# A change to a kernel

A Trainium2 kernel in Tile for eight cores. Each change is traced through the code before it is run; then its result is given, and at the end why.

## The inputs

From the reference program:

~~~python
kernel_name = 'mk_xattn_ffn_d1_seqx_r4_f7578e'
~~~

The reference program's inputs, by name, type and shape, before any split over the cores:

~~~text
x: bfloat16 [4, 512, 512]
ctx_2048: bfloat16 [4, 512, 512]
L0_ffn_Wg: bfloat16 [512, 4]
L0_ffn_bg: bfloat16 [4]
L0_ffn_W1: bfloat16 [4, 512, 2048]
L0_ffn_W2: bfloat16 [4, 2048, 512]
~~~

## The kernel

This version passes the check below. Lines that stand in the diff are not repeated here, as marked.

~~~python
import concourse.bass as bass
import concourse.tile as tile
from concourse import mybir
from concourse.libnrt import PhysicalAddress, get_dma_mask_from_physical, logical_to_physical_core_id
F32 = mybir.dt.float32
BF = mybir.dt.bfloat16
ALU = mybir.AluOpType
ACT = mybir.ActivationFunctionType
AX = mybir.AxisListType
GROUPS = [list(range(8))]
def input_shard_spec():
    rows = (("core_a", "core_b"), "hbm", None)
    return {
        "x": rows,
        "ctx_2048": rows,
        "L0_ffn_W1": (("core_a", "core_b"), None, None),
        "L0_ffn_W2": (("core_a", "core_b"), None, None),
    }
N_ENG = 8
def root_of(arm):
    first = arm.logical - arm.logical % 8
    phys = logical_to_physical_core_id(first, arm.node_id_4)
    pa = PhysicalAddress.from_phys(phys)
    mask, left = 0, get_dma_mask_from_physical(arm.pa.phys, phys)
    for e in reversed(range(16)):
        if (left >> e) & 1 and mask.bit_count() < N_ENG:
            mask |= 1 << e
    return pa, mask
def kernel(tc, ins, outs):
    nc = tc.nc
    x, ctx = ins["x"], ins["ctx_2048"]
    wg, bg, w1, w2 = ins["L0_ffn_Wg"], ins["L0_ffn_bg"], ins["L0_ffn_W1"], ins["L0_ffn_W2"]
    out = outs[0]
    V, S, G, T = nc.vector, nc.scalar, nc.gpsimd, nc.tensor
    pid = V.partition_id()
    pid_all = nc.partition_id()
    with tc.sbuf_pool(name="const", bufs=1) as cp, \
# ... lines 38 to 128 stand in the diff
                        hs = slice(64 * h, 64 * h + 64)
# ... lines 130 to 326 stand in the diff
                                           op0=ALU.mult, op1=ALU.add)
                    cand = wp.tile([128, 1], F32, name="cand")
                    V.scalar_tensor_tensor(out=cand[:], in0=cnt[:], scalar=step, in1=pre[:], op0=ALU.mult, op1=ALU.add)
                lo = wp.tile([128, 1], F32, name="lo")
                V.scalar_tensor_tensor(out=lo[:], in0=cnt[:], scalar=step, in1=lom[:], op0=ALU.mult, op1=ALU.add)
            xe = cp.tile([128, 17, 2], BF, name="xe")
            V.memset(xe[:, 16, :], 0.0)
            V.tensor_scalar(out=xe[:, 0:16, 0], in0=stk[:], scalar1=-2 * H, scalar2=lo[:], op0=ALU.add, op1=ALU.is_ge)
            V.scalar_tensor_tensor(out=xe[:, 0:16, 1], in0=stk[:], scalar=lo[:], in1=xe[:, 0:16, 0],
                                   op0=ALU.is_ge, op1=ALU.subtract)
            pp = ps.tile([128, 17, 2], F32, name="pp", tag="sm")
            T.matmul(pp[:], lhsT=tri[:], rhs=xe[:], start=True, stop=False)
# ... lines 339 to 345 stand in the diff
            V.scalar_tensor_tensor(out=u1[:], in0=pp[:, 0:16, 0], scalar=-1000.0, in1=xe[:, 0:16, 0], op0=ALU.add, op1=ALU.mult)
            u2 = wp.tile([128, 16], F32, name="u2")
            V.scalar_tensor_tensor(out=u2[:], in0=pp[:, 0:16, 1], scalar=ngt[:], in1=xe[:, 0:16, 1], op0=ALU.add, op1=ALU.mult)
            mine = cp.tile([128, 16], F32, name="mine")
            V.scalar_tensor_tensor(out=mine[:], in0=u1[:], scalar=744.0, in1=u2[:], op0=ALU.add, op1=ALU.add)
            slb = cp.tile([128, 16], BF, name="slb")
            V.tensor_scalar(out=slb[:], in0=mine[:], scalar1=256.0, scalar2=None, op0=ALU.min)
            n3 = cc.remote_dma_broadcast_einops(slall[:], slb[:], remote_sem=cc.sems[2], repeat="R p f -> S p R f")
            cc.wait_inc(cc.sems[2], n3, acquire=[slall[:]])
        oh = cp.tile([128, 16, 256], BF, name="oh")
        for c in range(16):
            V.tensor_scalar(out=oh[:, c, :], in0=iotaH[:], scalar1=mine[:, c:c + 1], scalar2=None, op0=ALU.is_equal)
        xs = cp.tile([128, 4, 256], BF, name="xs")
        dp = [pb.tile([128, 2, 512], F32, name=f"dp{i}", tag="big") for i in range(2)]
        for c in range(16):
            for d in range(4):
                T.matmul(dp[d // 2][:, d % 2, 0:256], lhsT=xall[:, c // 2, c % 2, 128 * d:128 * d + 128], rhs=oh[:, c, :],
                         start=(c == 0), stop=(c == 15))
        V.tensor_copy(out=xs[:, 0:2, :], in_=dp[0][:, :, 0:256])
        S.copy(out=xs[:, 2:4, :], in_=dp[1][:, :, 0:256])
        slo = wp.tile([128, 4, 2], BF, name="slo")
        V.tensor_copy(out=slo[:], in_=slall[:].rearrange("p (e h) c -> p e h c", h=2)[:, :, 0, bass.ds(pid * 2, 2)])
        pbf = wp.tile([128, 4, 2], BF, name="pbf")
        V.tensor_scalar(out=pbf[:], in0=s8s[:].rearrange("p t e -> p e t"), scalar1=-8.0, scalar2=None, op0=ALU.add)
        srow = cp.tile([128, 4, 256], BF, name="srow")
        prow = cp.tile([128, 4, 256], BF, name="prow")
        for src, dst in ((slo, srow), (pbf, prow)):
            bp = pb.tile([128, 2, 512], F32, name="bp", tag="big")
            bv = bp[:].rearrange("p a (b c) -> p (a b) c", b=2)
            for e in range(4):
                for t in range(2):
                    T.matmul(bv[:, e, 128 * t:128 * t + 128], lhsT=src[:, e, t:t + 1].broadcast_to([128, 128]), rhs=idb[:],
                             start=True, stop=True)
            V.tensor_copy(out=dst[:], in_=bv)
        comb = cp.tile([128, 16, 256], BF, name="comb")
        for c in range(16):
            e, k = c // 4, c % 4
            V.scalar_tensor_tensor(out=comb[:, c, :], in0=srow[:, e, :], scalar=iotap[:, k:k + 1], in1=prow[:, e, :],
                                   op0=ALU.is_equal, op1=ALU.mult)
        hT = cp.tile([128, 16, 256], BF, name="hT")
        for g in range(8):
            hp = ps.tile([128, 2, 256], F32, name="hp", tag="sm")
            for i in range(2):
                ht = 128 * (2 * g + i)
                for k in range(4):
                    T.matmul(hp[:, i, :], lhsT=w1s[:, k, ht:ht + 128], rhs=xs[:, k, :], start=(k == 0), stop=(k == 3))
            S.activation(out=hT[:, 2 * g:2 * g + 2, :], in_=hp[:], func=ACT.Gelu)
        ov2 = out[:, :, :].flatten().rearrange("(r t p d) -> p r t d", r=8, t=2, p=128)
        yh = [cp.tile([128, 2, 256], BF, name=f"y{h}") for h in range(2)]
        yall = [cp.tile([128, 8, 2, 256], BF, name=f"yall{h}") for h in range(2)]
        fo = [cp.tile([128, 256], BF, name=f"fo{i}") for i in range(4)]
        oall = [cp.tile([128, 8, 256], BF, name=f"oall{i}") for i in range(4)]
        with tc.collective(replica_groups=GROUPS, sems=6,
                           shared_outs=[yall[0][:], yall[1][:]] + [o[:] for o in oall]) as cc:
            for h in range(2):
                yp = ps.tile([128, 2, 256], F32, name="yp", tag="sm")
                for s in range(2):
                    for k in range(16):
                        T.matmul(yp[:, s, :], lhsT=hT[:, k, 128 * s:128 * s + 128],
                                 rhs=w2s[:, k, 256 * h:256 * h + 256], start=(k == 0), stop=(k == 15))
                V.tensor_copy(out=yh[h][:], in_=yp[:])
                n = cc.remote_dma_broadcast_einops(yall[h][:], yh[h][:], remote_sem=cc.sems[h], repeat="R p t f -> S p R t f")
                cc.wait_inc(cc.sems[h], n, acquire=[yall[h][:]])
            for h in range(2):
                for t in range(2):
                    op = ps.tile([128, 256], F32, name="op", tag="sm")
                    for c in range(16):
                        T.matmul(op[:], lhsT=comb[:, c, 128 * t:128 * t + 128], rhs=yall[h][:, c // 2, c % 2, :],
                                 start=(c == 0), stop=(c == 15))
                    V.tensor_tensor(out=fo[2 * h + t][:], in0=op[:], in1=x1[:, t, 256 * h:256 * h + 256], op=ALU.add)
# ... lines 416 to 429 stand in the diff
~~~

## The check

Each version is built for the chip and then run in the instruction-level simulator with its race detector on. The run must end, and the outputs must be finite and agree with the reference within bounds. A version can fail by a data race, a semaphore race, a deadlock, NaN or inf, wrong values, a read of memory that it has not written, or a refusal by the build. The simulator fills memory that was never written with NaN and refuses most reads of bytes that still belong to an earlier tile. Tile gives a tile its slot at its first write; tiles of one tag take their slots in the order in which the code first writes them, while other ready work may be reordered; a deadlock over slots is found when the kernel is built.

## Change 1, to the kernel above

~~~diff
--- before.py
+++ after.py
@@ -38,91 +38,174 @@
          tc.sbuf_pool(name="work", bufs=2) as wp, \
          tc.psum_pool(name="pb", bufs=3) as pb, \
          tc.psum_pool(name="ps", bufs=2) as ps:
-        xt = [cp.tile([128, 512], BF, name=f"xt{t}") for t in range(2)]
-        ct = [cp.tile([128, 512], BF, name=f"ct{t}") for t in range(2)]
-        for t in range(2):
-            nc.sync.dma_start(out=xt[t][:], in_=x[0, 128 * t:128 * t + 128, :])
-            nc.sync.dma_start(out=ct[t][:], in_=ctx[0, 128 * t:128 * t + 128, :])
-        diff = cp.tile([128, 128], F32, name="diff")
-        G.iota(diff[:], pattern=[[1, 128]], base=0, channel_multiplier=-1, allow_small_or_imprecise_dtypes=True)
-        eps = cp.tile([128, 1], F32, name="eps")
-        V.memset(eps[:], 1e-5)
-        lb = cp.tile([128, 1], F32, name="lb")
-        V.memset(lb[:], 0.34657359027997264 * 30)
-        l5 = cp.tile([128, 1], F32, name="l5")
-        V.memset(l5[:], 0.34657359027997264 * 30 + 1.6094379124341003)
-        tiny = cp.tile([128, 1], F32, name="tiny")
-        V.memset(tiny[:], 1e-30)
-        bd64 = cp.tile([128, 128], BF, name="bd64")
-        V.memset(bd64[:], 0.0)
-        for g in range(2):
-            V.memset(bd64[64 * g:64 * g + 64, 64 * g:64 * g + 64], 1.0)
-        zero = cp.tile([128, 512], BF, name="zero")
-        V.memset(zero[:], 0.0)
-        S.preload_act_table_set("natural_log_exp_and_others")
-        idb = cp.tile([128, 128], BF, name="idb")
-        V.tensor_scalar(out=idb[:], in0=diff[:], scalar1=0.0, scalar2=None, op0=ALU.is_equal)
-        def warm(tile, n):
-            for _ in range(n):
-                T.matmul(tile[:, 0, :], lhsT=zero[:, 0:128], rhs=zero[:], start=True, stop=True)
-        kn = [cp.tile([128, 512], BF, name=f"kn{t}") for t in range(2)]
-        qn = [cp.tile([128, 512], BF, name=f"qn{t}") for t in range(2)]
-        vT = cp.tile([128, 4, 4, 65], BF, name="vT")
-        G.memset(vT[:, :, :, 64:65], 1.0)
-        xT = cp.tile([128, 4, 256], BF, name="xT")
-        def unit(src, sq, dst, bias, floor):
-            ss = ps.tile([128, 512], F32, name="ss", tag="sm")
-            T.matmul(ss[:], lhsT=bd64[:], rhs=sq[:], start=True, stop=True)
-            ln = wp.tile([128, 512], F32, name="ln")
-            S.activation(out=ln[:], in_=ss[:], func=ACT.Ln, scale=float(2.0 ** 30), bias=tiny[:])
-            rn = wp.tile([128, 512], F32, name="rn")
-            S.activation(out=rn[:], in_=ln[:], func=ACT.Exp, scale=-0.5, bias=bias[:])
-            V.scalar_tensor_tensor(out=dst[:], in0=rn[:], scalar=floor, in1=src[:], op0=ALU.min, op1=ALU.mult)
-        def trans(src, t, first):
-            tp = ps.tile([128, 4, 128], BF, name="tp", tag="sm")
+        ET = mybir.EngineType
+        with tc.manual_schedule(engines={ET.PE, ET.Activation, ET.DVE, ET.Pool}):
+            xt = [cp.tile([128, 512], BF, name=f"xt{t}") for t in range(2)]
+            ct = [cp.tile([128, 512], BF, name=f"ct{t}") for t in range(2)]
+            for t in range(2):
+                nc.sync.dma_start(out=xt[t][:], in_=x[0, 128 * t:128 * t + 128, :])
+                nc.sync.dma_start(out=ct[t][:], in_=ctx[0, 128 * t:128 * t + 128, :])
+            wgb = cp.tile([128, 4, 4], BF, name="wgb")
+            nc.sync.dma_start(out=wgb[:], in_=wg.rearrange("(k p) e -> p k e", p=128))
+            bgb = cp.tile([128, 4], BF, name="bgb")
+            nc.sync.dma_start(out=bgb[:], in_=bg[None, :].broadcast_to([128, 4]))
+            w1s = cp.tile([128, 4, 2048], BF, name="w1s")
+            w2s = cp.tile([128, 16, 512], BF, name="w2s")
             for k in range(4):
-                T.transpose(tp[:, k, :], src[:, 128 * k:128 * k + 128], idb[:])
-            if first:
+                nc.sync.dma_start(out=w1s[:, k, :], in_=w1[0, 128 * k:128 * (k + 1), :])
+            for k in range(4):
+                nc.sync.dma_start(
+                    out=w2s[:, 4 * k:4 * k + 4, :],
+                    in_=w2[0, 512 * k:512 * (k + 1), :].rearrange("(k p) d -> p k d", p=128))
+            S.preload_act_table_set("natural_log_exp_and_others")
+            zero = cp.tile([128, 512], BF, name="zero")
+            V.memset(zero[:], 0.0)
+            eps = cp.tile([128, 1], F32, name="eps")
+            V.memset(eps[:], 1e-5)
+            tiny = cp.tile([128, 1], F32, name="tiny")
+            V.memset(tiny[:], 1e-30)
+            bd64 = cp.tile([128, 128], BF, name="bd64")
+            V.memset(bd64[:], 0.0)
+            for g in range(2):
+                V.memset(bd64[64 * g:64 * g + 64, 64 * g:64 * g + 64], 1.0)
+            lb = cp.tile([128, 1], F32, name="lb")
+            V.memset(lb[:], 0.34657359027997264 * 30)
+            l5 = cp.tile([128, 1], F32, name="l5")
+            V.memset(l5[:], 0.34657359027997264 * 30 + 1.6094379124341003)
+            c64 = cp.tile([128, 128], BF, name="c64")
+            V.memset(c64[:], 1.0 / 64)
+            oneb = cp.tile([128, 128], BF, name="oneb")
+            V.memset(oneb[:], 1.0)
+            diff = cp.tile([128, 128], F32, name="diff")
+            G.iota(diff[:], pattern=[[1, 128]], base=0, channel_multiplier=-1, allow_small_or_imprecise_dtypes=True)
+            idb = cp.tile([128, 128], BF, name="idb")
+            G.tensor_scalar(out=idb[:], in0=diff[:], scalar1=0.0, scalar2=None, op0=ALU.is_equal)
+            vT = cp.tile([128, 4, 4, 65], BF, name="vT")
+            G.memset(vT[:, :, :, 64:65], 1.0)
+            idf = cp.tile([128, 128], F32, name="idf")
+            G.tensor_scalar(out=idf[:], in0=diff[:], scalar1=0.0, scalar2=None, op0=ALU.is_equal)
+            iota = cp.tile([128, 512], BF, name="iota")
+            G.iota(iota[:], pattern=[[1, 512]], base=-256, channel_multiplier=0, allow_small_or_imprecise_dtypes=True)
+            cidx = cp.tile([128, 1], F32, name="cidx")
+            G.iota(cidx[:], pattern=[[0, 1]], base=0, channel_multiplier=1, allow_small_or_imprecise_dtypes=True)
+            iotap = cp.tile([128, 4], F32, name="iotap")
+            G.iota(iotap[:], pattern=[[128, 4]], base=-256, channel_multiplier=1, allow_small_or_imprecise_dtypes=True)
+            tri = cp.tile([128, 128], BF, name="tri")
+            G.tensor_scalar(out=tri[:], in0=diff[:], scalar1=0.5, scalar2=None, op0=ALU.is_gt)
+            h3 = cp.tile([128, 2, 4, 4], BF, name="h3")
+            ntri = cp.tile([128, 4, 4], F32, name="ntri")
+            sel4 = cp.tile([32, 2, 4], F32, name="sel4")
+            selb = cp.tile([32, 2, 4], F32, name="selb")
+            iotan = cp.tile([128, 128], BF, name="iotan")
+            def pool_consts():
+                G.memset(h3[:], 0.0)
+                G.memset(ntri[:], 0.0)
+                for i in range(1, 4):
+                    G.memset(ntri[:, i, 0:i], -1e-30)
+                G.iota(sel4[:], pattern=[[-16, 2], [-4, 4]], base=0, channel_multiplier=1, allow_small_or_imprecise_dtypes=True)
+                G.tensor_scalar(out=selb[:], in0=sel4[:], scalar1=-0.5, scalar2=None, op0=ALU.is_gt)
+                G.tensor_scalar(out=sel4[:], in0=sel4[:], scalar1=3.5, scalar2=None, op0=ALU.is_lt)
+                G.tensor_tensor(out=selb[:], in0=selb[:], in1=sel4[:], op=ALU.mult)
+                G.tensor_scalar(out=iotan[:], in0=iota[:, 256:384], scalar1=1.0 / 128, scalar2=None, op0=ALU.mult)
+            def tile_of(shape, dt, name):
+                return cp.tile(shape, dt, name=name)
+            kn = [tile_of([128, 512], BF, f"kn{t}") for t in range(2)]
+            qn = [tile_of([128, 512], BF, f"qn{t}") for t in range(2)]
+            xT = tile_of([128, 4, 256], BF, "xT")
+            st1 = [tile_of([128, 6], F32, f"st1{t}") for t in range(2)]
+            mv1 = [tile_of([128, 2], F32, f"mv1{t}") for t in range(2)]
+            rs1 = [tile_of([128, 1], F32, f"rs1{t}") for t in range(2)]
+            sqk = [tile_of([128, 512], BF, f"sqk{t}") for t in range(2)]
+            sqq = [tile_of([128, 512], BF, f"sqq{t}") for t in range(2)]
+            q0 = [tile_of([128, 512], F32, f"q0{t}") for t in range(2)]
+            lns = [tile_of([128, 512], F32, f"ln{i}") for i in range(2)]
+            rk = [tile_of([128, 512], F32, f"rk{t}") for t in range(2)]
+            rq = [tile_of([128, 512], F32, f"rq{t}") for t in range(2)]
+            negm = tile_of([128, 2, 4, 2], BF, "negm")
+            att = [tile_of([128, 2, 128], F32, f"att{u}") for u in range(4)]
+            x1 = tile_of([128, 2, 512], F32, "x1")
+            xn = tile_of([128, 2, 512], BF, "xn")
+            lg = tile_of([128, 2, 4], F32, "lg")
+            st2 = tile_of([128, 2, 2, 6], F32, "st2")
+            mv2 = tile_of([128, 2, 2], F32, "mv2")
+            rs2 = tile_of([128, 2], F32, "rs2")
+            mk = tile_of([128, 2], BF, "mk")
+            lpx = tile_of([128, 2, 4], F32, "lpx")
+            lx = [tile_of([128, 4], F32, f"lx{t}") for t in range(2)]
+            iotaH = tile_of([128, 256], BF, "iotaH")
+            sel = tile_of([32, 2], BF, "sel")
+            wgc = tile_of([128, 4, 4], F32, "wgc")
+            wg3 = tile_of([128, 4, 3, 4], BF, "wg3")
+            wgr = tile_of([128, 4, 4], F32, "wgr")
+            cm = tile_of([128, 2, 4, 128], BF, "cm")
+            wbar = tile_of([128, 1, 4], F32, "wbar")
+            bgf = tile_of([128, 4], F32, "bgf")
+            s8s = tile_of([128, 2, 4], F32, "s8s")
+            pay = tile_of([32, 128], BF, "pay")
+            cpay = tile_of([128, 4], BF, "cpay")
+            lom0 = tile_of([128, 1], F32, "lom0")
+            def warm(tile, n, on):
+                m = on.shape[-1]
+                for _ in range(n):
+                    T.matmul(tile[0:m, 0, :], lhsT=on, rhs=zero[:], start=True, stop=True)
+            def pse(shape, name, dt=F32):
+                return ps.tile(shape, dt, name=name, tag="sm")
+            def big(shape, name):
+                return pb.tile(shape, F32, name=name, tag="big")
+            def bn(t):
+                V.bn_stats(out=st1[t][:], in_=xt[t][:])
+                V.bn_aggr(out=mv1[t][:], in_=st1[t][:])
+            def rstd(t):
+                S.activation(out=rs1[t][:], in_=mv1[t][:, 1:2], func=ACT.Ln, bias=eps[:])
+                S.activation(out=rs1[t][:], in_=rs1[t][:], func=ACT.Exp, scale=-0.5)
+            def sums(sq, name):
+                ss = pse([128, 512], name)
+                T.matmul(ss[:], lhsT=bd64[:], rhs=sq[:], start=True, stop=True)
+                return ss
+            def ln_of(i, ss):
+                S.activation(out=lns[i][:], in_=ss[:], func=ACT.Ln, scale=float(2.0 ** 30), bias=tiny[:])
+            def exp_of(i, dst, bias):
+                S.activation(out=dst[:], in_=lns[i][:], func=ACT.Exp, scale=-0.5, bias=bias[:])
+            def center(E, t):
+                E.tensor_scalar(out=q0[t][:], in0=xt[t][:], scalar1=mv1[t][:, 0:1], scalar2=rs1[t][:], op0=ALU.subtract, op1=ALU.mult)
+            def kfin(t):
+                V.scalar_tensor_tensor(out=kn[t][:], in0=rk[t][:], scalar=1e12, in1=ct[t][:], op0=ALU.min, op1=ALU.mult)
+            def qfin(t):
+                V.scalar_tensor_tensor(out=qn[t][:], in0=rq[t][:], scalar=5e12, in1=q0[t][:], op0=ALU.min, op1=ALU.mult)
+            def trans(src, name):
+                tp = pse([128, 4, 128], name, BF)
+                for k in range(4):
+                    T.transpose(tp[:, k, :], src[:, 128 * k:128 * k + 128], idb[:])
+                return tp
+            def v_evac(t, tp):
                 V.tensor_copy(out=vT[:, :, 2 * t:2 * t + 2, 0:64], in_=tp[:].rearrange("p k (h d) -> p k h d", h=2))
-            else:
-                V.tensor_copy(out=xT[:, :, 128 * t:128 * t + 128], in_=tp[:])
-        def prologue(t):
-            sqk = wp.tile([128, 512], BF, name="sqk")
-            V.tensor_tensor(out=sqk[:], in0=ct[t][:], in1=ct[t][:], op=ALU.mult)
-            st1 = wp.tile([128, 6], F32, name="st1")
-            mv1 = wp.tile([128, 2], F32, name="mv1")
-            V.bn_stats(out=st1[:], in_=xt[t][:])
-            V.bn_aggr(out=mv1[:], in_=st1[:])
-            rs1 = wp.tile([128, 1], F32, name="rs1")
-            S.activation(out=rs1[:], in_=mv1[:, 1:2], func=ACT.Ln, bias=eps[:])
-            S.activation(out=rs1[:], in_=rs1[:], func=ACT.Exp, scale=-0.5)
-            q0 = wp.tile([128, 512], F32, name="q0")
-            V.tensor_scalar(out=q0[:], in0=xt[t][:], scalar1=mv1[:, 0:1], scalar2=rs1[:], op0=ALU.subtract, op1=ALU.mult)
-            unit(ct[t], sqk, kn[t], lb, 1e12)
-            sqq = wp.tile([128, 512], BF, name="sqq")
-            S.activation(out=sqq[:], in_=q0[:], func=ACT.Square)
-            unit(q0, sqq, qn[t], l5, 5e12)
-        negm = cp.tile([128, 2, 4, 2], BF, name="negm")
-        x1T = cp.tile([128, 4, 256], F32, name="x1T")
-        x1 = cp.tile([128, 2, 512], F32, name="x1")
-        xn = cp.tile([128, 2, 512], BF, name="xn")
-        lg = cp.tile([128, 2, 4], F32, name="lg")
-        st2 = cp.tile([128, 2, 2, 6], F32, name="st2")
-        mv2 = cp.tile([128, 2, 2], F32, name="mv2")
-        rs2 = cp.tile([128, 2], F32, name="rs2")
-        smt = {}
-        def scores(u):
-            t, qh = u // 2, u % 2
-            for qj in (2 * qh, 2 * qh + 1):
-                sp = pb.tile([128, 2, 512], F32, name="sp", tag="big")
+            def scores(u, i):
+                t, qj = u // 2, 2 * (u % 2) + i
+                sp = big([128, 2, 512], "sp")
                 for h in range(2):
                     hs = slice(64 * h, 64 * h + 64)
                     T.matmul(sp[:, h, :], lhsT=qn[t][hs, 128 * qj:128 * qj + 128], rhs=kn[t][hs, :], start=True, stop=True)
+                return sp
+            def smax(u, i, sp):
+                t, qj = u // 2, 2 * (u % 2) + i
                 V.tensor_reduce(out=negm[:, t, qj, :], in_=sp[:], axis=AX.X, op=ALU.max, negate=True)
-        def weights(u):
-            t, qh = u // 2, u % 2
-            for kp in range(2):
-                sp = pb.tile([128, 2, 2, 256], F32, name="st", tag="big")
+            def maxrow(u, E):
+                t, qh = u // 2, u % 2
+                mp = pse([128, 256], "mp")
+                for h in range(2):
+                    hs = slice(64 * h, 64 * h + 64)
+                    for j in range(2):
+                        T.matmul(mp[hs, 128 * j:128 * j + 128], lhsT=negm[:, t, 2 * qh + j, h:h + 1].broadcast_to([128, 64]),
+                                 rhs=idb[:], start=True, stop=True)
+                mt = wp.tile([128, 256], BF, name="mt")
+                if E is S:
+                    S.copy(out=mt[:], in_=mp[:])
+                else:
+                    V.tensor_copy(out=mt[:], in_=mp[:])
+                return mt
+            def weights(u, kp, mt):
+                t, qh = u // 2, u % 2
+                sp = big([128, 2, 2, 256], "st")
                 for k in range(2):
                     kk = 128 * (2 * kp + k)
                     for h in range(2):
@@ -130,197 +213,285 @@
                         T.matmul(sp[:, h, k, :], lhsT=kn[t][hs, kk:kk + 128], rhs=qn[t][hs, 256 * qh:256 * qh + 256],
                                  start=True, stop=False)
                     for h in range(2):
-                        for j in range(2):
-                            T.matmul(sp[:, h, k, 128 * j:128 * j + 128],
-                                     lhsT=negm[:, t, 2 * qh + j, h:h + 1].broadcast_to([128, 128]), rhs=idb[:],
-                                     start=False, stop=(j == 1))
+                        hs = slice(64 * h, 64 * h + 64)
+                        T.matmul(sp[:, h, k, :], lhsT=c64[hs, :], rhs=mt[hs, :], start=False, stop=True)
+                return sp
+            def expo(sp):
                 sm = wp.tile([128, 2, 2, 256], BF, name="smT", bufs=4)
                 S.activation(out=sm[:], in_=sp[:], func=ACT.Exp)
-                smt[u, kp] = sm
-        def values(u):
-            t, qh = u // 2, u % 2
-            ov = ps.tile([128, 2, 2, 65], F32, name="ov", tag="sm")
-            for h in range(2):
+                return sm
+            def values(u, half, sm, ov):
+                t = u // 2
+                for n in range(8):
+                    h, j, k = n // 4, n // 2 % 2, n % 2
+                    T.matmul(ov[:, j, h, :], lhsT=sm[:, h, k, 128 * j:128 * j + 128],
+                             rhs=vT[:, 2 * half + k, 2 * t + h, :], start=(half == 0 and n == 0), stop=(half == 1 and n == 7))
+            def atts(u, ov):
+                rd = wp.tile([128, 2, 2, 1], F32, name="rd")
+                V.reciprocal(out=rd[:], in_=ov[:, :, :, 64:65])
+                V.tensor_tensor(out=att[u][:].rearrange("p j (h d) -> p j h d", h=2), in0=ov[:, :, :, 0:64],
+                                in1=rd[:].broadcast_to([128, 2, 2, 64]), op=ALU.mult)
+            def rows(u):
+                t, qh = u // 2, u % 2
+                xp = pse([128, 256], "xp")
+                T.matmul(xp[:], lhsT=idb[:], rhs=xt[t][:, 256 * qh:256 * qh + 256], start=True, stop=False)
                 for j in range(2):
-                    for k in range(4):
-                        T.matmul(ov[:, j, h, :], lhsT=smt[u, k // 2][:, h, k % 2, 128 * j:128 * j + 128],
-                                 rhs=vT[:, k, 2 * t + h, :], start=(k == 0), stop=(k == 3))
-            rd = wp.tile([128, 2, 2, 1], F32, name="rd")
-            V.reciprocal(out=rd[:], in_=ov[:, :, :, 64:65])
-            at = wp.tile([128, 2, 2, 64], F32, name="at")
-            V.tensor_tensor(out=at[:], in0=ov[:, :, :, 0:64], in1=rd[:].broadcast_to([128, 2, 2, 64]), op=ALU.mult)
-            own = slice(128 * t, 128 * t + 128)
-            V.tensor_tensor(
-                out=x1T[:, 2 * qh:2 * qh + 2, own], in0=at[:].rearrange("p j h d -> p j (h d)"),
-                in1=xT[:, 2 * qh:2 * qh + 2, own], op=ALU.add)
-            xp = ps.tile([128, 256], F32, name="xp", tag="sm")
-            for j in range(2):
-                T.transpose(xp[:, 128 * j:128 * j + 128], x1T[:, 2 * qh + j, own], idf[:])
-            V.bn_stats(out=st2[:, t, qh, :], in_=xp[:])
-            S.copy(out=x1[:, t, 256 * qh:256 * qh + 256], in_=xp[:])
-        def norm2(t):
-            V.bn_aggr(out=mv2[:, t, :], in_=st2[:, t, :, :])
-            lp = ps.tile([128, 4], F32, name="lp", tag="sm")
-            for j in range(4):
-                T.matmul(lp[:], lhsT=x1T[:, j, 128 * t:128 * t + 128], rhs=wgc[:, j, :], start=(j == 0), stop=(j == 3))
-            S.activation(out=rs2[:, t:t + 1], in_=mv2[:, t, 1:2], func=ACT.Ln, bias=eps[:])
-            S.activation(out=rs2[:, t:t + 1], in_=rs2[:, t:t + 1], func=ACT.Exp, scale=-0.5)
-            lgt = lg[:, t, :]
-            V.scalar_tensor_tensor(out=lgt, in0=lp[:], scalar=rs2[:, t:t + 1], in1=bgf[:], op0=ALU.mult, op1=ALU.add)
-            nmx = wp.tile([128, 1], F32, name="nmx")
-            V.tensor_reduce(out=nmx[:], in_=lgt, axis=AX.X, op=ALU.max, negate=True)
-            em = wp.tile([128, 4], F32, name="em")
-            S.activation(out=em[:], in_=lgt, func=ACT.Exp, bias=nmx[:])
-            c1 = wp.tile([128, 4, 4], F32, name="c1")
-            V.tensor_tensor(out=c1[:], in0=lgt.unsqueeze(1).broadcast_to([128, 4, 4]),
-                            in1=lgt.unsqueeze(2).broadcast_to([128, 4, 4]), op=ALU.subtract)
-            V.tensor_tensor(out=c1[:], in0=c1[:], in1=ntri[:], op=ALU.is_gt)
-            rk = wp.tile([128, 4], F32, name="rk")
-            V.tensor_reduce(out=rk[:], in_=c1[:], axis=AX.X, op=ALU.add)
-            sm = wp.tile([128, 1], F32, name="sm")
-            V.scalar_tensor_tensor(out=em[:], in0=rk[:], scalar=1.5, in1=em[:], op0=ALU.is_lt, op1=ALU.mult, accum_out=sm[:])
-            V.reciprocal(out=sm[:], in_=sm[:])
-            s8 = s8s[:, t, :]
-            V.tensor_scalar(out=s8, in0=em[:], scalar1=sm[:], scalar2=8.0, op0=ALU.mult, op1=ALU.add)
-            hm = wp.tile([128, 2, 4], F32, name="hm")
-            V.tensor_scalar(out=hm[:, 0, :], in0=s8, scalar1=65528.0, scalar2=None, op0=ALU.add)
-            V.tensor_scalar(out=hm[:, 1, :], in0=s8, scalar1=504.0, scalar2=None, op0=ALU.add)
-            V.tensor_scalar(out=h3[:, t, :, 0], in0=hm[:, 0, :], scalar1=-65536.0, scalar2=None, op0=ALU.add)
-            V.scalar_tensor_tensor(out=h3[:, t, :, 1], in0=hm[:, 1, :], scalar=-512.0, in1=h3[:, t, :, 0],
-                                   op0=ALU.add, op1=ALU.subtract)
-            V.scalar_tensor_tensor(out=h3[:, t, :, 2], in0=s8, scalar=504.0, in1=hm[:, 1, :],
-                                   op0=ALU.add, op1=ALU.subtract)
-            hp = ps.tile([16, 128], BF, name="hp", tag="sm")
-            T.transpose(hp[:], h3[:, t].rearrange("p e k -> p (e k)"), idb[:])
-            V.tensor_copy(out=pay[:, 128 * t:128 * t + 128], in_=hp[:])
-        def normed(t):
-            V.tensor_scalar(out=xn[:, t, :], in0=x1[:, t, :], scalar1=mv2[:, t, 0:1],
-                            scalar2=rs2[:, t:t + 1], op0=ALU.subtract, op1=ALU.mult)
-        s8s = cp.tile([128, 2, 4], F32, name="s8s")
-        pay = cp.tile([16, 256], BF, name="pay")
-        jk = pb.tile([128, 2, 512], F32, name="jk", tag="big")
-        warm(jk, 6)
-        prologue(0)
-        warm(jk, 4)
-        wgb = cp.tile([128, 4, 4], BF, name="wgb")
-        nc.sync.dma_start(out=wgb[:], in_=wg.rearrange("(k p) e -> p k e", p=128))
-        bgb = cp.tile([128, 4], BF, name="bgb")
-        nc.sync.dma_start(out=bgb[:], in_=bg[None, :].broadcast_to([128, 4]))
-        w1s = cp.tile([128, 4, 2048], BF, name="w1s")
-        w2s = cp.tile([128, 16, 512], BF, name="w2s")
-        for k in range(4):
-            nc.sync.dma_start(out=w1s[:, k, :], in_=w1[0, 128 * k:128 * (k + 1), :])
-        for k in range(4):
-            nc.sync.dma_start(
-                out=w2s[:, 4 * k:4 * k + 4, :],
-                in_=w2[0, 512 * k:512 * (k + 1), :].rearrange("(k p) d -> p k d", p=128))
-        idf = cp.tile([128, 128], F32, name="idf")
-        G.tensor_scalar(out=idf[:], in0=diff[:], scalar1=0.0, scalar2=None, op0=ALU.is_equal)
-        tri = cp.tile([128, 128], BF, name="tri")
-        G.tensor_scalar(out=tri[:], in0=diff[:], scalar1=0.5, scalar2=None, op0=ALU.is_gt)
-        oneb = cp.tile([128, 128], BF, name="oneb")
-        G.memset(oneb[:], 1.0)
-        cidx = cp.tile([128, 1], F32, name="cidx")
-        G.iota(cidx[:], pattern=[[0, 1]], base=0, channel_multiplier=1, allow_small_or_imprecise_dtypes=True)
-        iota = cp.tile([128, 512], BF, name="iota")
-        G.iota(iota[:], pattern=[[1, 512]], base=-256, channel_multiplier=0, allow_small_or_imprecise_dtypes=True)
-        iotap = cp.tile([128, 4], F32, name="iotap")
-        G.iota(iotap[:], pattern=[[128, 4]], base=-256, channel_multiplier=1, allow_small_or_imprecise_dtypes=True)
-        ntri = cp.tile([128, 4, 4], F32, name="ntri")
-        G.memset(ntri[:], 0.0)
-        for i in range(1, 4):
-            G.memset(ntri[:, i, 0:i], -1e-30)
-        sel4 = cp.tile([16, 4], F32, name="sel4")
-        G.iota(sel4[:], pattern=[[-4, 4]], base=0, channel_multiplier=1, allow_small_or_imprecise_dtypes=True)
-        selb = cp.tile([16, 4], F32, name="selb")
-        G.tensor_scalar(out=selb[:], in0=sel4[:], scalar1=-0.5, scalar2=None, op0=ALU.is_gt)
-        G.tensor_scalar(out=sel4[:], in0=sel4[:], scalar1=3.5, scalar2=None, op0=ALU.is_lt)
-        G.tensor_tensor(out=selb[:], in0=selb[:], in1=sel4[:], op=ALU.mult)
-        h3 = cp.tile([128, 2, 4, 4], BF, name="h3")
-        G.memset(h3[:], 0.0)
-        iotaH = cp.tile([128, 256], BF, name="iotaH")
-        sel = cp.tile([16, 1], BF, name="sel")
-        wgc = cp.tile([128, 4, 4], F32, name="wgc")
-        wbar = cp.tile([128, 1, 4], F32, name="wbar")
-        bgf = cp.tile([128, 4], F32, name="bgf")
-        def late_consts():
-            V.tensor_copy(out=iotaH[:], in_=iota[:, bass.ds((pid % 2) * 256, 256)])
-            V.tensor_copy(out=sel[:], in_=selb[:, bass.ds(pid // 2, 1)])
-            wps = ps.tile([128, 4], F32, name="wps", tag="sm")
+                    T.matmul(xp[:, 128 * j:128 * j + 128], lhsT=att[u][:, j, :], rhs=idf[:], start=False, stop=(j == 1))
+                return xp
+            def bn2(u, xp):
+                V.bn_stats(out=st2[:, u // 2, u % 2, :], in_=xp[:])
+            def x1c(u, xp):
+                t, qh = u // 2, u % 2
+                S.copy(out=x1[:, t, 256 * qh:256 * qh + 256], in_=xp[:])
+            def rstd2(t):
+                S.activation(out=rs2[:, t:t + 1], in_=mv2[:, t, 1:2], func=ACT.Ln, bias=eps[:])
+                S.activation(out=rs2[:, t:t + 1], in_=rs2[:, t:t + 1], func=ACT.Exp, scale=-0.5)
+            def logits_x():
+                for t in range(2):
+                    lq = pse([128, 3, 4], "lq")
+                    for j in range(4):
+                        T.matmul(lq[:].rearrange("p k e -> p (k e)"), lhsT=xT[:, j, 128 * t:128 * t + 128],
+                                 rhs=wg3[:, j].rearrange("p k e -> p (k e)"), start=(j == 0), stop=(j == 3))
+                    V.tensor_reduce(out=lpx[:, t, :], in_=lq[:].rearrange("p k e -> p e k"), axis=AX.X, op=ALU.add)
+            def logits_a(t):
+                lp = pse([128, 4], "lp")
+                for j in range(4):
+                    T.matmul(lp[:], lhsT=att[2 * t + j // 2][:, j % 2, :], rhs=wgc[:, j, :], start=(j == 0), stop=(j == 3))
+                return lp
+            def logits_b(t):
+                V.scalar_tensor_tensor(out=lx[t][:], in0=lpx[:, t, :], scalar=rs2[:, t:t + 1], in1=bgf[:], op0=ALU.mult, op1=ALU.add)
+            def logits(t, lp):
+                V.scalar_tensor_tensor(out=lg[:, t, :], in0=lp[:], scalar=rs2[:, t:t + 1], in1=lx[t][:], op0=ALU.mult, op1=ALU.add)
+            def gate(t):
+                lgt = lg[:, t, :]
+                nmx = wp.tile([128, 1], F32, name="nmx")
+                V.tensor_reduce(out=nmx[:], in_=lgt, axis=AX.X, op=ALU.max, negate=True)
+                em = wp.tile([128, 4], F32, name="em")
+                S.activation(out=em[:], in_=lgt, func=ACT.Exp, bias=nmx[:])
+                c1 = wp.tile([128, 4, 4], F32, name="c1")
+                V.tensor_tensor(out=c1[:], in0=lgt.unsqueeze(1).broadcast_to([128, 4, 4]),
+                                in1=lgt.unsqueeze(2).broadcast_to([128, 4, 4]), op=ALU.subtract)
+                V.tensor_tensor(out=c1[:], in0=c1[:], in1=ntri[:], op=ALU.is_gt)
+                rk_ = wp.tile([128, 4], F32, name="rk_")
+                V.tensor_reduce(out=rk_[:], in_=c1[:], axis=AX.X, op=ALU.add)
+                sm = wp.tile([128, 1], F32, name="sm")
+                V.scalar_tensor_tensor(out=em[:], in0=rk_[:], scalar=1.5, in1=em[:], op0=ALU.is_lt, op1=ALU.mult, accum_out=sm[:])
+                V.reciprocal(out=sm[:], in_=sm[:])
+                s8 = s8s[:, t, :]
+                V.tensor_scalar(out=s8, in0=em[:], scalar1=sm[:], scalar2=8.0, op0=ALU.mult, op1=ALU.add)
+                hm = wp.tile([128, 2, 4], F32, name="hm")
+                V.tensor_scalar(out=hm[:, 0, :], in0=em[:], scalar1=sm[:], scalar2=65536.0, op0=ALU.mult, op1=ALU.add)
+                V.tensor_scalar(out=hm[:, 1, :], in0=em[:], scalar1=sm[:], scalar2=512.0, op0=ALU.mult, op1=ALU.add)
+                V.tensor_scalar(out=h3[:, t, :, 0], in0=hm[:, 0, :], scalar1=-65536.0, scalar2=None, op0=ALU.add)
+                V.scalar_tensor_tensor(out=h3[:, t, :, 1], in0=hm[:, 1, :], scalar=-512.0, in1=h3[:, t, :, 0],
+                                       op0=ALU.add, op1=ALU.subtract)
+                V.scalar_tensor_tensor(out=h3[:, t, :, 2], in0=s8, scalar=504.0, in1=hm[:, 1, :],
+                                       op0=ALU.add, op1=ALU.subtract)
+                sv = wp.tile([128, 4], F32, name="sv")
+                V.tensor_scalar(out=sv[:], in0=s8, scalar1=-8.0, scalar2=None, op0=ALU.add)
+                return sv
+            def cmask(t, sv, e):
+                V.tensor_scalar(out=cm[:, t, e, :], in0=iotan[:], scalar1=sv[:, e:e + 1], scalar2=None, op0=ALU.is_le)
+            def normed(t):
+                G.tensor_scalar(out=xn[:, t, :], in0=x1[:, t, :], scalar1=mv2[:, t, 0:1], scalar2=rs2[:, t:t + 1],
+                                op0=ALU.subtract, op1=ALU.mult)
+            jk = big([128, 2, 512], "jk")
+            V.memset(lom0[:], -(2.0 ** -7) - 2.0 ** -21)
+            warm(jk, 5, zero[:, 0:128])
+            S.activation(out=sqk[0][:], in_=ct[0][:], func=ACT.Square)
+            bn(0)
+            rstd(0)
+            bn(1)
+            center(V, 0)
+            V.tensor_tensor(out=sqq[0][:], in0=q0[0][:], in1=q0[0][:], op=ALU.mult)
+            ss = sums(sqk[0], "ssk0")
+            ln_of(0, ss)
+            exp_of(0, rk[0], lb)
+            rstd(1)
+            tp = trans(ct[0], "tpc0")
             for k in range(4):
-                T.matmul(wps[:], lhsT=oneb[:], rhs=wgb[:, k, :], start=(k == 0), stop=(k == 3))
-            V.tensor_scalar(out=wbar[:, 0, :], in0=wps[:], scalar1=1.0 / 512, scalar2=None, op0=ALU.mult)
+                T.matmul(jk[:, 1, 0:4], lhsT=oneb[:], rhs=wgb[:, k, :], start=(k == 0), stop=(k == 3))
+            warm(jk, 2, sqk[0][:, 0:128])
+            v_evac(0, tp)
+            ss = sums(sqq[0], "ssq0")
+            ln_of(1, ss)
+            exp_of(1, rq[0], l5)
+            kfin(0)
+            V.tensor_scalar(out=wbar[:, 0, :], in0=jk[:, 1, 0:4], scalar1=1.0 / 512, scalar2=None, op0=ALU.mult)
             V.tensor_tensor(out=wgc[:], in0=wgb[:], in1=wbar[:].broadcast_to([128, 4, 4]), op=ALU.subtract)
             V.tensor_copy(out=bgf[:], in_=bgb[:])
-        scores(0)
-        prologue(1)
-        trans(ct[0], 0, True)
-        scores(1)
-        late_consts()
-        weights(0)
-        scores(2)
-        trans(xt[0], 0, False)
-        values(0)
-        weights(1)
-        trans(ct[1], 1, True)
-        scores(3)
-        trans(xt[1], 1, False)
-        values(1)
-        weights(2)
-        norm2(0)
-        values(2)
-        weights(3)
-        values(3)
-        norm2(1)
-        for t in range(2):
-            normed(t)
+            tp = trans(ct[1], "tpc1")
+            warm(jk, 4, sqq[0][:, 0:128])
+            v_evac(1, tp)
+            S.activation(out=sqk[1][:], in_=ct[1][:], func=ACT.Square)
+            center(G, 1)
+            G.tensor_tensor(out=sqq[1][:], in0=q0[1][:], in1=q0[1][:], op=ALU.mult)
+            G.tensor_copy(out=wg3[:, :, 0, :], in_=wgc[:])
+            G.tensor_tensor(out=wgr[:], in0=wgc[:], in1=wg3[:, :, 0, :], op=ALU.subtract)
+            G.tensor_copy(out=wg3[:, :, 1, :], in_=wgr[:])
+            G.tensor_tensor(out=wg3[:, :, 2, :], in0=wgr[:], in1=wg3[:, :, 1, :], op=ALU.subtract)
+            pool_consts()
+            ss = sums(sqk[1], "ssk1")
+            ln_of(0, ss)
+            exp_of(0, rk[1], lb)
+            tp = trans(xt[0], "tpx0")
+            S.copy(out=xT[:, :, 0:128], in_=tp[:])
+            qfin(0)
+            sp = {}
+            for u, i in ((0, 0), (0, 1), (1, 0)):
+                sp[u, i] = scores(u, i)
+                smax(u, i, sp[u, i])
+            ss = sums(sqq[1], "ssq1")
+            ln_of(1, ss)
+            tp = trans(xt[1], "tpx1")
+            exp_of(1, rq[1], l5)
+            S.copy(out=xT[:, :, 128:256], in_=tp[:])
+            sp[1, 1] = scores(1, 1)
+            mt = maxrow(0, S)
+            logits_x()
+            smax(1, 1, sp[1, 1])
+            w = weights(0, 0, mt)
+            e00 = expo(w)
+            w2_ = weights(0, 1, mt)
+            kfin(1)
+            qfin(1)
+            mt1 = maxrow(1, S)
+            e01 = expo(w2_)
+            w = weights(1, 0, mt1)
+            e10 = expo(w)
+            sa = scores(2, 0)
+            smax(2, 0, sa)
+            w = weights(1, 1, mt1)
+            e11 = expo(w)
+            ov = pse([128, 2, 2, 65], "ov")
+            values(0, 0, e00, ov)
+            values(0, 1, e01, ov)
+            atts(0, ov)
+            sb = scores(2, 1)
+            smax(2, 1, sb)
+            sa = scores(3, 0)
+            ov = pse([128, 2, 2, 65], "ov")
+            values(1, 0, e10, ov)
+            values(1, 1, e11, ov)
+            atts(1, ov)
+            smax(3, 0, sa)
+            sb = scores(3, 1)
+            smax(3, 1, sb)
+            mt2 = maxrow(2, S)
+            xp0 = rows(0)
+            bn2(0, xp0)
+            w = weights(2, 0, mt2)
+            e20 = expo(w)
+            w = weights(2, 1, mt2)
+            e21 = expo(w)
+            mt3 = maxrow(3, V)
+            x1c(0, xp0)
+            xp1 = rows(1)
+            bn2(1, xp1)
+            V.bn_aggr(out=mv2[:, 0, :], in_=st2[:, 0, :, :])
+            x1c(1, xp1)
+            rstd2(0)
+            V.tensor_copy(out=iotaH[:], in_=iota[:, bass.ds((pid % 2) * 256, 256)])
+            V.tensor_copy(out=sel[:], in_=selb[:, :, bass.ds(pid // 2, 1)].rearrange("p t o -> p (t o)"))
+            w = weights(3, 0, mt3)
+            e30 = expo(w)
+            w = weights(3, 1, mt3)
+            e31 = expo(w)
+            lp = logits_a(0)
+            logits_b(0)
+            logits(0, lp)
+            normed(0)
+            ov = pse([128, 2, 2, 65], "ov")
+            values(2, 0, e20, ov)
+            values(2, 1, e21, ov)
+            atts(2, ov)
+            sv0 = gate(0)
+            ov = pse([128, 2, 2, 65], "ov")
+            values(3, 0, e30, ov)
+            xp2 = rows(2)
+            values(3, 1, e31, ov)
+            bn2(2, xp2)
+            x1c(2, xp2)
+            atts(3, ov)
+            xp3 = rows(3)
+            bn2(3, xp3)
+            V.bn_aggr(out=mv2[:, 1, :], in_=st2[:, 1, :, :])
+            V.tensor_copy(out=mk[:], in_=mv2[:, 1, :])
+            rstd2(1)
+            jk2 = big([128, 2, 512], "jk2")
+            lp = logits_a(1)
+            warm(jk2, 6, mk[:])
+            logits_b(1)
+            logits(1, lp)
+            sv1 = gate(1)
+            x1c(3, xp3)
+            normed(1)
+            hp = pse([32, 128], "hp", BF)
+            T.transpose(hp[:], h3[:].rearrange("p t e k -> p (t e k)"), idb[:])
+            for e in range(2):
+                cmask(0, sv0, e)
+                cmask(1, sv1, e)
+            V.tensor_copy(out=pay[:], in_=hp[:])
+            for e in range(2, 4):
+                cmask(0, sv0, e)
+                cmask(1, sv1, e)
+            cn = pse([128, 4], "cn")
+            for e in range(4):
+                for t in range(2):
+                    T.matmul(cn[:, e:e + 1], lhsT=cm[:, t, e, :], rhs=oneb[:, 0:1], start=(t == 0), stop=(t == 1))
+            V.tensor_copy(out=cpay[:], in_=cn[:])
+            warm(jk2, 4, h3[:].rearrange("p t e k -> p (t e k)"))
         H = 2.0 ** -21
-        rall = cp.tile([16, 8, 256], BF, name="rall")
+        rall = cp.tile([32, 8, 128], BF, name="rall")
         xall = cp.tile([128, 8, 2, 512], BF, name="xall")
         slall = cp.tile([128, 8, 16], BF, name="slall")
-        with tc.collective(replica_groups=GROUPS, shared_outs=[rall[:], xall[:], slall[:]], sems=3) as cc:
+        call = cp.tile([128, 8, 4], BF, name="call")
+        with tc.collective(replica_groups=GROUPS, shared_outs=[rall[:], xall[:], slall[:], call[:]], sems=4) as cc:
             n1 = cc.remote_dma_broadcast_einops(rall[:], pay[:], remote_sem=cc.sems[0], repeat="R p f -> S p R f")
+            n4 = cc.remote_dma_broadcast_einops(call[:], cpay[:], remote_sem=cc.sems[3], repeat="R p f -> S p R f")
             n2 = cc.remote_dma_broadcast_einops(xall[:], xn[:], remote_sem=cc.sems[1], repeat="R p t f -> S p R t f")
             cc.wait_inc(cc.sems[0], n1, acquire=[rall[:]])
+            cc.wait_inc(cc.sems[3], n4, acquire=[call[:]])
             cc.wait_inc(cc.sems[1], n2, acquire=[xall[:]])
-            jk = pb.tile([128, 2, 512], F32, name="jk2", tag="big")
-            warm(jk, 8)
+            warm(jk2, 3, h3[:].rearrange("p t e k -> p (t e k)"))
             rep = []
             for g in range(2):
                 rp = pb.tile([128, 2, 512], F32, name=f"rep{g}", tag="big")
                 for i in range(2):
-                    r = 4 * g + 2 * i
-                    T.matmul(rp[:, i, :], lhsT=sel[:].broadcast_to([16, 128]),
-                             rhs=rall[:, r:r + 2, :].rearrange("p r f -> p (r f)"), start=True, stop=True)
+                    T.matmul(rp[:, i, :], lhsT=sel[:, g:g + 1].broadcast_to([32, 128]),
+                             rhs=rall[:, 4 * i:4 * i + 4, :].rearrange("p r f -> p (r f)"), start=True, stop=True)
                 rep.append(rp)
             tk = ps.tile([128, 16], F32, name="tk", tag="sm")
-            for c in range(16):
-                T.matmul(tk[:, c:c + 1], lhsT=rall[:, c // 2, 128 * (c % 2):128 * (c % 2) + 128], rhs=sel[:], start=True, stop=True)
+            for r in range(8):
+                T.matmul(tk[:, 2 * r:2 * r + 2], lhsT=rall[:, r, :], rhs=sel[:], start=True, stop=True)
             stk = cp.tile([128, 16], F32, name="stk")
-            lo = wp.tile([128, 1], F32, name="lo")
-            V.memset(lo[:], -H)
-            cand = wp.tile([128, 1], F32, name="cand")
-            V.tensor_scalar(out=cand[:], in0=cidx[:], scalar1=2.0 ** -7, scalar2=-H, op0=ALU.mult, op1=ALU.add)
             bits = (7, 14, 20)
+            lo = None
             for r in range(3):
                 step = 2.0 ** -bits[r]
+                ind = wp.tile([128, 1], BF, name="ind")
                 cd = wp.tile([128, 1], F32, name="cd")
-                jd = wp.tile([128, 1024], BF, name="jd")
-                V.tensor_scalar(out=jd[:], in0=rep[0][:].rearrange("p a b -> p (a b)"), scalar1=cand[:], scalar2=None,
-                                op0=ALU.is_ge, op1=ALU.add, accum_out=cd[:])
-                ca = wp.tile([128, 1], F32, name="ca")
-                ja = wp.tile([128, 1024], BF, name="ja")
-                S.activation(out=ja[:], in_=rep[1][:].rearrange("p a b -> p (a b)"), func=ACT.Sign, scale=-1.0,
-                             bias=cand[:], accum_out=ca[:])
-                ind = wp.tile([128, 1], BF, name="ind")
-                V.tensor_scalar(out=ind[:], in0=cd[:], scalar1=2.0, scalar2=ca[:], op0=ALU.mult, op1=ALU.is_ge)
+                if r == 0:
+                    V.tensor_reduce(out=cd[:], in_=call[:, :, bass.ds(pid // 2, 1)].rearrange("p r o -> p o r"), axis=AX.X, op=ALU.add)
+                    V.tensor_scalar(out=ind[:], in0=cd[:], scalar1=511.5, scalar2=None, op0=ALU.is_ge)
+                else:
+                    jd = wp.tile([128, 1024], BF, name="jd")
+                    V.tensor_scalar(out=jd[:], in0=rep[0][:].rearrange("p a b -> p (a b)"), scalar1=cand[:], scalar2=None,
+                                    op0=ALU.is_ge, op1=ALU.add, accum_out=cd[:])
+                    ca = wp.tile([128, 1], F32, name="ca")
+                    ja = wp.tile([128, 1024], BF, name="ja")
+                    S.activation(out=ja[:], in_=rep[1][:].rearrange("p a b -> p (a b)"), func=ACT.Sign, scale=-1.0,
+                                 bias=cand[:], accum_out=ca[:])
+                    V.tensor_scalar(out=ind[:], in0=cd[:], scalar1=2.0, scalar2=ca[:], op0=ALU.mult, op1=ALU.is_ge)
                 cnt = ps.tile([128, 1], F32, name="cnt", tag="sm")
                 T.matmul(cnt[:], lhsT=oneb[:], rhs=ind[:], start=True, stop=True)
-                warm(jk, 4)
-                if r == 0:
+                if r:
+                    warm(jk2, 4 if r < 2 else 2, ind[:].broadcast_to([128, 128]))
+                else:
                     V.tensor_copy(out=stk[:], in_=tk[:])
-                lom = wp.tile([128, 1], F32, name="lom")
-                V.tensor_scalar(out=lom[:], in0=lo[:], scalar1=-step, scalar2=None, op0=ALU.add)
+                lom = lom0 if r == 0 else wp.tile([128, 1], F32, name="lom")
+                if r:
+                    V.tensor_scalar(out=lom[:], in0=lo[:], scalar1=-step, scalar2=None, op0=ALU.add)
                 if r < 2:
                     pre = wp.tile([128, 1], F32, name="pre")
                     V.scalar_tensor_tensor(out=pre[:], in0=cidx[:], scalar=2.0 ** -bits[r + 1], in1=lom[:],
@@ -339,7 +510,9 @@
             for c in range(16):
                 T.matmul(pp[:, c + 1:17, :], lhsT=oneb[:], rhs=xe[:, c:c + 1, :].broadcast_to([128, 16 - c, 2]),
                          start=False, stop=(c == 15))
-            warm(jk, 4)
+            warm(jk2, 4, xe[:].rearrange("p c k -> p (c k)"))
+            glu = wp.tile([128, 1], F32, name="glu")
+            S.activation(out=glu[:], in_=lo[:], func=ACT.Gelu)
             ngt = wp.tile([128, 1], F32, name="ngt")
             V.tensor_scalar(out=ngt[:], in0=pp[:, 16, 0:1], scalar1=-1000.0, scalar2=None, op0=ALU.add)
             u1 = wp.tile([128, 16], F32, name="u1")
@@ -416,14 +589,15 @@
             for arm in tc.SwitchCoreId([mybir.EngineType.Pool]):
                 rank = arm.logical % 8
                 pa, mask = root_of(arm)
-                for i in range(4):
+                for i in range(4 if rank else 0):
                     cc.remote_dma(oall[i][:, rank, :], fo[i][:], remote_sem=cc.sems[2 + i],
                                   pid=pa.pnc, routing_id=pa.rid, dma_engine_mask=mask)
                 if rank == 0:
                     for i in range(4):
-                        cc.wait_inc(cc.sems[2 + i], 8 * N_ENG, acquire=[oall[i][:]])
+                        cc.wait_inc(cc.sems[2 + i], 7 * N_ENG, acquire=[oall[i][:]])
         with tc.If(pid_all == 0):
             for i in range(4):
                 h, t = i // 2, i % 2
                 eng = nc.sync if i % 2 == 0 else nc.scalar
-                eng.dma_start(out=ov2[:, :, t, 256 * h:256 * h + 256], in_=oall[i][:])
+                eng.dma_start(out=ov2[:, 0, t, 256 * h:256 * h + 256], in_=fo[i][:])
+                eng.dma_start(out=ov2[:, 1:8, t, 256 * h:256 * h + 256], in_=oall[i][:, 1:8, :])
~~~

### Trace

1. The diff, hunk by hunk.
   - Hunk 1: the first part moves under `tc.manual_schedule` for four engines. Pool tags `sm` (2 slots of one bank) and `big` (3 slots of two banks) are rewritten first to last. New tiles include `att`, `c64`, `wg3`, `cm`, `iotan`, `cpay`, `lom0`. `h3` goes out as one 32-row payload.
   - Collective part: `rall` becomes [32, 8, 128], `call` and a fourth semaphore are added, and round 0 counts from `call`.
   - Hunk 2: `warm(jk2, ...)` and a dummy Gelu into `glu`.
   - Hunk 3: rank 0 no longer sends to itself, its wait is `7 * N_ENG`, and its own rows leave from `fo`.

2. Slots of `sm` under a fixed order. Does a first write ever precede the last access of the tile it must replace? `ssk0`, `tpc0`, `ssq0`, `tpc1`, `ssk1`, `tpx0`, `ssq1`, `tpx1`, `mp`, both `lq` and the first two `ov` are each read out before the next `sm` tile is written.
   - Middle: `xp0` stays live until `x1c(0)` while `maxrow(3, V)` uses one more, so two are live.
   - Late: `ov` of u=3 and `xp2` are two; then `xp3` (until `x1c(3)`) and `lp` of `logits_a(1)` are two. `hp` and `cn` follow `x1c(3)`.
   - Never three, and the code order itself is a valid execution, so fixed queues cannot form a cycle here.

3. Slots of `big`. `jk` ends with `warm(jk, 4, sqq[0][:, 0:128])`, before the first `scores`. Each `sp` is reduced at once, except `sp[1, 1]`, reduced before `weights(0, 0, mt)`. `w2_` waits for `expo(w2_)`, with nothing else of the tag written between. At the end `jk2`, `rep0` and `rep1` are three of three; `dp` comes after the last `warm(jk2, 4, ...)`. Two banks times three plus two is eight banks.

4. Work tiles. `smT` has `bufs=4`: e00, e01, e10, e11 are live together, and e20 is written after `values(1, 1, e11, ov)`. Then e20, e21, e30, e31 make four. `mt` never has more than one live, and `sv` reaches two. None exceeds its slots.

5. Written bits in `ov`. The only start is `half == 0 and n == 0`. It clears the bank and writes j=0, h=0; n=1 has k=1 and adds. n=2 is the first write to j=1, h=0, finds clear bits and overwrites. n=7 adds, and half 1 adds everywhere. The tile is 260 fp32, 1040 bytes, one bank. The Trainium skill's PSUM page gives exactly this idiom: one start per bank, later groups on disjoint columns. `xp2`, begun between the halves, sits in the other slot.

6. `rows(u)`. `idb` times `xt` starts all 256 columns; then `att[u][:, j, :]` against `idf` adds columns 0:128 and 128:256. `att` is channel by token, so its product is token by channel, matching x. The sum is x1 as before.

7. The maximum's path. `mp[hs, ...]` gets `negm` of head h on 64 partitions, with column tile 0 or 64. `c64[hs, :]` sums 64 equal values times 1/64, exact in bf16 and fp32, which gives the same bias as before. Could row tiles meet in one bank? `sp[:, h, k, :]` has one bank per h, and each h uses only rows `hs`, so each bank sees one row tile. The start for k=1 clears bits only after the k=0 group has had its c64 matmul.

8. Readers before writers? `scores(2, 0)` needs `kn[1]` and `qn[1]`: `kfin(1)`, `qfin(1)` stand before it. `logits_x` needs `wg3` and both `xT` halves: the Pool split and both `S.copy` lines precede. `gate(0)` writes `h3[:, t, :, 0..2]`; slice 3 comes from `G.memset(h3[:], 0.0)` in `pool_consts()`, called earlier. `lns[0]` is rewritten only after `exp_of(0, rk[0], lb)`. `normed(1)` follows `x1c(2)`, `x1c(3)` and `rstd2(1)`. All are closed.

9. Engines and operands. Pool now runs `center(G, 1)` and `normed`, whose operands are `xt`, `q0`, `x1`, `mv1`, `mv2`, `rs1`, `rs2`, `xn`: all SBUF, so the ban on PSUM is kept. Warm-up widths are 128, 2, 32 and 34, each written as `tile[0:m, 0, :]`; the stationary operands are written earlier, and `jk` and `jk2` results of row 0 are unread. `wbar` reads `jk[:, 1, 0:4]`, a different bank from the warm-ups.

10. Logits. `wg3` splits centred weights into three bf16 pieces against exact bf16 x; `lpx` sums the pieces, and the att part is fp32. rs2 scales both and `bgf` is added once in `lx`. This equals the removed x1T product.

11. Payload. Row p = 16t + 4e + k. `selb` takes p - 16t - 4e between -0.5 and 3.5, that is k = 0..3. For rank 5 (e=2) `sel` column 0 picks rows 8..11 and column 1 rows 24..27. `tk[:, 2r:2r+2]` therefore gives chunk 2r + t, as the later `c // 2`, `c % 2` expects. `rep[g]` holds t = g for eight ranks, 1024 values, so the two cover 2048. Does the new `hm` change the sum? The pieces telescope to `(s8 + 504) - 512`, whatever `hm` rounds to. Whether `rearrange("p t o -> p (t o)")` merges a size-one dim of step 1 with step 4 is a builder matter that no printed line settles; the view itself is a plain two-element stride.

12. Round 0. `iotan` is j/128, exact in bf16. `cn[j, e]` counts up to 256 tokens, exact in bf16 `cpay`. Each column's start clears bits only after the previous column's pair is done. Eight ranks sum in fp32 `cd`, tested against 511.5, that is 512 or more. The old test was `2*cd >= ca`, with ca = 1024 - 2G, hence also 512. j=0 always passes. `lom0` is -(2^-7) - 2^-21, equal to the old -H - step. `cand` is set in round 0 before round 1 uses it. `sv` against j/128 and tk values against j/128 - H could differ only by a rounding at a boundary, and later rounds still search inside that cell.

13. Semaphores. `cc.sems[3]` serves only `call`, under `sems=4`; `slall` keeps index 2. In the last collective seven senders each add `N_ENG` = 8, so 56 = `7 * N_ENG`. Ranks 1 to 7 do not wait, as before.

14. Output. `ov2[:, 0, t, ...]` is [128, 256] from `fo[i]`, i = 2h + t, matching h = i // 2 and t = i % 2. `ov2[:, 1:8, ...]` is seven rows from `oall[i][:, 1:8, :]`. `oall[:, 0, :]` is unwritten and unread.

15. Space. The const tiles add to roughly 167 KiB and the work tiles to about 20 KiB, under the 208 KiB usable.

16. Weighing. No fault was found. The riskiest new access is `ov` with a single start over four groups, closed by the bit rule of step 5. Next is `xp3` held across `lp`, closed by the two-slot count of step 2. The residue is the merge in step 11 and builder rules not shown. The forecast is a pass.

Verdict before the run: it passes the check (chance of passing: 82 in 100).

### Result

The version passed the check.

## Why change 1 passed

A near version deadlocked:

~~~text
concourse.bass_interp.DeadlockException: Deadlock detected!
Tile lp_622 (needed by I-623, InstMatmult from kernel.py::259) is waiting for a slot of tag 'sm' of pool 'ps' (bufs=2); all of that tag's slots are held by xp_596, xp_612.
If the tiles on a line above must be live at the same time, raise bufs= for their tag or give some of them another tag.
Core 0, ins I-624, InstMatmult from kernel.py::259 deadlocked waiting for instruction I-623, InstMatmult from kernel.py::259 to start in instruction I-624
Core 0, ins I-625, InstMatmult from kernel.py::259 deadlocked waiting for instruction I-624, InstMatmult from kernel.py::259 to start in instruction I-625
[cut]
~~~

From that version to this one:

~~~diff
--- before.py
+++ after.py
@@ -412,4 +412,5 @@
             values(3, 1, e31, ov)
             bn2(2, xp2)
+            x1c(2, xp2)
             atts(3, ov)
             xp3 = rows(3)
@@ -424,5 +425,4 @@
             logits(1, lp)
             sv1 = gate(1)
-            x1c(2, xp2)
             x1c(3, xp3)
             normed(1)
~~~

The tightest place is tag `sm`, whose pool has `bufs=2`. Near the end `xp2`, `xp3` and the `lp` of `logits_a(1)` follow one another. In this version `x1c(2, xp2)` stands right after `bn2(2, xp2)`, ahead of `xp3 = rows(3)`. It is the last read of `xp2`, so at `lp` only `xp3` is held and a slot is free.

In the near version `x1c(2, xp2)` stood after `sv1 = gate(1)`, next to `x1c(3, xp3)`. The message names the state: `lp_622` waits, with both slots held by `xp_596` and `xp_612`. These are `xp2` and `xp3`, since `x1c(0, xp0)` and `x1c(1, xp1)` stand before the first `logits_a`.

The cycle follows from the code. Both slots are released only by the `S.copy` in `x1c`. On the manually scheduled Activation queue those copies stood behind the `S.activation` in `gate(1)`. That activation reads `lg`, which `logits(1, lp)` writes from the `lp` that has no slot.

The deciding rule, taken from the message, is that a tile whose tag has all slots held waits for a release. In this version `x1c(3, xp3)` may stay behind the gate, because `xp3` and `lp` fill only two slots. A run in the simulator settles nothing about the chip.

The trace in hindsight. Step 2 decided it: `xp3` and `lp` "are two". It rests on `x1c(2, xp2)` preceding `lp = logits_a(1)`, a line that step 2 does not quote; step 16 ranks this place second, behind `ov`.

Step 3 is false in "Each `sp` is reduced at once, except `sp[1, 1]`": `sa = scores(3, 0)` also waits, since `values(1, ...)` and `atts(1, ov)` stand before `smax(3, 0, sa)`. No `big` tile is written between, so its conclusion stands.

Step 1's hunk numbers end at 3; the diff has four.

Step 11 left the merge of `"p t o -> p (t o)"` to the builder; the pass settles that it builds. Step 12's boundary rounding was not proved harmless in general; the run shows only that these inputs pass.

To carry over. When a kernel is moved under `tc.manual_schedule`, check for each tile of a tag that the last reader of the tile it must replace does not stand, on its own engine's queue, behind an instruction that depends on the new tile.
